# A change to a kernel

A Trainium2 kernel in raw Bass. Each change is traced through the code before it is run; then its result is given, and at the end why.

## The inputs

From the reference program:

~~~python
kernel_name = 'mk_flamingo_gated_d2_seqx_r4_48b796'
~~~

The reference program's inputs, by name, type and shape:

~~~text
x: float32 [32, 128, 256]
ctx_1024: float32 [32, 128, 256]
mask_1x1xSxS2_bk0: bool [1, 1, 128, 128]
g_xattn: float32 [2]
g_ffn: float32 [2]
L0_xattn_Wt: float32 [128, 128]
L0_xattn_Wp: float32 [128, 128]
L0_xattn_Wg: float32 [128, 128]
L0_xattn_Wz: float32 [8, 16, 16]
L0_xattn_gamma: float32 [128]
L0_xattn_beta: float32 [128]
L0_ffn_w_router: float32 [256, 8]
L0_ffn_wi: float32 [8, 256, 1024]
L0_ffn_wo: float32 [8, 1024, 256]
L1_xattn_Wq: float32 [256, 1024]
L1_xattn_Wk: float32 [256, 1024]
L1_xattn_Wv: float32 [256, 1024]
L1_xattn_Wo: float32 [1024, 256]
L1_xattn_rel_bias: float32 [16, 32]
L1_ffn_gate_w: float32 [16, 256]
L1_ffn_e_bias: float32 [16]
L1_ffn_gate_proj: float32 [16, 128, 256]
L1_ffn_up_proj: float32 [16, 128, 256]
L1_ffn_down_proj: float32 [16, 256, 128]
L1_ffn_shared_gate_w: float32 [128, 256]
L1_ffn_shared_up_w: float32 [128, 256]
L1_ffn_shared_down_w: float32 [256, 128]
~~~

## The kernel

This version passes the check below. Parts that the changes do not touch are left out, as marked.

~~~python
from contextlib import ExitStack
import numpy as np
import concourse.bass as bass
from concourse import mybir
F32 = mybir.dt.float32
F32R = mybir.dt.float32r
BF16 = mybir.dt.bfloat16
I32 = mybir.dt.int32
ALU = mybir.AluOpType
ACT = mybir.ActivationFunctionType
AX = mybir.AxisListType
P = 128
B, S, D = 32, 128, 256
# ... lines 14 to 17 left out
E0, F0, CAP = 8, 1024, 160
HALVES = 2
TILES = B // HALVES
SLOTS = P
REST = CAP - SLOTS
SIZES = (SLOTS, SLOTS, HALVES * REST)
STARTS = (0, SLOTS, 2 * SLOTS)
PARTS = len(SIZES)
# ... lines 26 to 53 left out
    def sb(self, name, shape, dt=F32):
        return self.ctx.enter_context(self.nc.sbuf_tensor(f"{self.tag}_{name}", shape, dt, side=self.side))
# ... lines 56 to 59 left out
def setup(nc, A, C):
    with ExitStack() as ctx:
# ... lines 62 to 67 left out
        def _(sp):
            sp.dma_start(graw[:, 0:2], A["g_xattn"].rearrange("(a n) -> a n", a=1).to_broadcast((P, 2))).then_inc(gates_in, 16)
            sp.dma_start(graw[:, 2:4], A["g_ffn"].rearrange("(a n) -> a n", a=1).to_broadcast((P, 2))).then_inc(gates_in, 16)
# ... lines 71 to 95 left out
def mix(nc, A, C, X2, XN, held):
    STEPS, NB = B // 4, 4
    W = NB * D
    with ExitStack() as ctx:
        m = Space(nc, ctx, "mix")
        sb, ps, sem = m.sb, m.ps, m.sem
# ... lines 102 to 307 left out
        def _(dve):
            dve.wait_ge(wz_in, 32)
            nc.vector.scalar_tensor_tensor(bdz[:].rearrange("p (g o) -> p g o", g=GROUPS), C["gsum"][:].rearrange("p (g o) -> p g o", g=GROUPS), float(GROUP),
                                           wz[:].unsqueeze(1).to_broadcast([P, GROUPS, GROUP]), ALU.mult, ALU.mult).then_inc(bdz_up, 1)
# ... lines 312 to 394 left out
                c(nc.vector.reciprocal(rs2[:], sd2[:]))
                nc.vector.scalar_tensor_tensor(mr2[:], mv2[:, :, 0], -1.0, rs2[:], ALU.mult, ALU.mult).then_inc(rs2_ready, 1)
                c.end()
            pair, last_back = over_steps(front, back)
            with dve.Fori(1, STEPS // 2) as h:
                pair(h)
            last_back()
            logits(STEPS - 1)
            dve.wait_ge(lg_copied, STEPS)
        @block.tensor
        def _(pe):
            pe.sem_inc(p_done, 2)
            pe.sem_inc(l_done, 1)
            pe.wait_ge(bdz_up, 1)
            nc.tensor.matmul(psS[:, 0:P], wt[:], bdz[:], start=True, stop=True).then_inc(w2_made, 1)
            held.bias_product(pe, psT)
            pe.wait_ge(w_split, 1)
            def products(n, p, h):
                def into(out, k, high, low, done):
                    for half in range(W // 512):
                        r = slice(half * 512, half * 512 + 512)
                        last = product(pe, out[:, r], (wh[:, k, :], wl[:, k, :]), (high[:, p, r], low[:, p, r]), True, True)
                    last.then_inc(done, 1)
                pe.wait_ge(lo_ready, n * 2 + 1)
                pe.wait_ge(gs_ready, n + 1)
                into(psG, 1, ch, cl, g_done)
                pe.wait_ge(w_ready, n + 1)
                into(psU, 2, ch, cl, u_done)
                pe.wait_ge(lo_ready, n * 2 + 2)
                pe.wait_ge(p_used, n + 1)
                into(psP, 0, xh, xl, p_done)
            def group_sums(n):
                pe.wait_ge(q_ready, n + 1)
                nc.tensor.matmul(psS[:, 0:3 * NB], C["gsum"][:], q[:].rearrange("p a b -> p (a b)"), start=True, stop=True).then_inc(s_ready, 1)
            def back(n, p, h, ahead):
                group_sums(n)
                if not isinstance(n, int) or n >= 1:
                    logits(n - 1)
                if ahead:
                    products(*ahead)
                pe.wait_ge(xn2_ready, n + 1)
                if not isinstance(n, int) or n >= 1:
                    pe.wait_ge(lg_copied, n)
                for r in range(KD):
                    pe.wait_ge(t_used, n * 2 + (r + 1))
                    for j in range(NB):
                        last = nc.tensor.transpose(psT[:, j * P:(j + 1) * P], xn[:, p, j * D + r * P:j * D + (r + 1) * P], C["ident"][:])
                    last.then_inc(t_done, 1)
            def logits(n):
                pe.wait_ge(t_used, n * 2 + 3)
                for j in range(NB):
                    for r in range(KD):
                        last = nc.tensor.matmul(psT[:, j * E0:(j + 1) * E0], xt[:, r * NB + j, :], wr[:, r, :],
                                                start=(r == 0), stop=(r == KD - 1))
                last.then_inc(l_done, 1)
            pair, last_back = over_steps(products, back)
            with pe.Fori(1, STEPS // 2) as h:
                pair(h)
            last_back()
            logits(STEPS - 1)
def first_of(v, link, values, best, rank, work, top, mask):
    n = values.shape[-1]
    link(v.tensor_tensor(work, values, best.unsqueeze(2).to_broadcast(values.shape), ALU.is_equal))
    link(v.tensor_tensor(work, work, rank.unsqueeze(1).to_broadcast(values.shape), ALU.mult))
    link(v.tensor_reduce(top, work, AX.X, ALU.max))
    return v.tensor_tensor(mask, work, top.unsqueeze(2).to_broadcast(values.shape), ALU.is_equal)
def load_expert(eng, A, raw, e, k):
    blocks = (KD, F0 // P)[k]
    return eng.dma_start(raw[:, k].rearrange("p (k f) -> p k f", k=blocks), A[("wi", "wo")[k]][bass.ds(e, 1)].rearrange("a (k p) f -> p (a k) f", p=P))
def route(nc, A, C, raw):
    NI = HALVES * 2 * TILES
    MK = HALVES * E0 * 2 * TILES
    V = 5
    with ExitStack() as ctx:
        m = Space(nc, ctx, "route")
        sb, ps, sem = m.sb, m.ps, m.sem
        lg = C["logits0"]
        mx = sb("mx", [P, B])
        pr = sb("pr", [P, B, E0])
        sm = sb("sm", [P, B])
# ... lines 475 to 481 stand in the diff
        reset = sb("reset", [P, HALVES * E0, 2 * TILES])
# ... lines 483 to 499 stand in the diff
        ix = sb("ix", [SLOTS, PARTS, E0])
        psC, psN = ps("psC", [P, MK]), ps("psN", [P, MK])
        psTab = ps("psTab", [SLOTS, PARTS, E0 * V])
        iotas, l_sub, e_up, mk_up, counted, hot, tabled, step = (sem(n) for n in ("iotas", "l_sub", "e_up", "mk_up", "counted", "hot", "tabled", "step"))
        raw_in = sem("raw_in")
        block = ctx.enter_context(nc.Block(no_gpsimd_drain=True))
        @block.gpsimd
        def _(pool):
            small = dict(allow_small_or_imprecise_dtypes=True)
            nc.gpsimd.iota(rank[:], [[-1, E0]], base=E0, channel_multiplier=0, **small)
            nc.gpsimd.iota(place[:], [[1, CAP]], base=0, channel_multiplier=0, **small)
            nc.gpsimd.iota(tileno[:], [[TILES, HALVES], [0, 2], [1, TILES]], base=1, channel_multiplier=0, **small)
            nc.gpsimd.iota(rowno[:], [[0, 1]], base=0, channel_multiplier=1, **small)
            nc.gpsimd.iota(free[:], [[0, 1]], base=DUMMY, channel_multiplier=1, **small)
            nc.gpsimd.iota(nfree[:], [[0, 1]], base=-DUMMY - P, channel_multiplier=-1, **small)
# ... lines 515 to 520 stand in the diff
        def _(sp):
            sp.sem_clear(C["spent_first"])
            sp.sem_clear(C["spent"])
            for k in range(2):
                load_expert(sp, A, raw, 0, k).then_inc(raw_in, 16)
            sp.wait_ge(raw_in, 32)
        @block.scalar
        def _(act):
            act.wait_ge(l_sub, 1)
            nc.scalar.activation(pr[:], pr[:], ACT.Exp).then_inc(e_up, 1)
        @block.tensor
        def _(pe):
            pe.wait_ge(mk_up, 1)
            flat = mk[:].rearrange("p h e k t -> p (h e k t)")
            nc.tensor.matmul(psC[:], C["tri"][:], flat, start=True, stop=True)
            nc.tensor.matmul(psN[:], C["ones"][:], flat, start=True, stop=True).then_inc(counted, 1)
            for h in range(HALVES):
                for out, slots in ((psTab[:, h, :], slice(0, SLOTS)), (psTab[h * REST:(h + 1) * REST, HALVES, :], slice(SLOTS, CAP))):
                    for i in range(2 * TILES):
                        if slots.start == 0 and i % TILES == 0:
# ... lines 541 to 547 stand in the diff
            link = Chain(dve, step, 0)
            bc = lambda a: a.unsqueeze(2).to_broadcast([P, B, E0])
            v = nc.vector
            dve.wait_ge(iotas, 2)
            link(v.tensor_reduce(mx[:], lg[:], AX.X, ALU.max))
            v.tensor_tensor(pr[:], lg[:], bc(mx[:]), ALU.subtract).then_inc(l_sub, 1)
            dve.wait_ge(e_up, 1)
            link(v.tensor_reduce(sm[:], pr[:], AX.X, ALU.add))
            link(v.reciprocal(sm[:], sm[:]))
            link(v.tensor_tensor(pr[:], pr[:], bc(sm[:]), ALU.mult))
            link(v.tensor_reduce(best[:, 0, :], pr[:], AX.X, ALU.max))
            link(first_of(v, link, pr[:], best[:, 0, :], rank[:], work[:], top[:], mask[:, 0]))
            link(v.scalar_tensor_tensor(rows(p2), rows(mask[:, 0]), -2.0, rows(pr), ALU.mult, ALU.add))
            link(v.tensor_reduce(best[:, 1, :], p2[:], AX.X, ALU.max))
            link(first_of(v, link, p2[:], best[:, 1, :], rank[:], work[:], top[:], mask[:, 1]))
            for k in range(2):
                for h in range(HALVES):
                    last = v.tensor_copy(mk[:, h, :, k, :], mask[:, k, h * TILES:(h + 1) * TILES, :].rearrange("p t e -> p e t"))
            last.then_inc(mk_up, 1)
            for k in range(2):
                last = v.tensor_copy(gk[:, :, k, :], best[:, k, :].rearrange("p (h t) -> p h t", h=HALVES))
            link(last)
            g = gk[:].rearrange("p h k t -> p (h k t)")
            link(v.tensor_copy(parts[:, 0], g))
            link(v.tensor_tensor(rest[:, 0], g, parts[:, 0], ALU.subtract))
            link(v.tensor_copy(parts[:, 1], rest[:, 0]))
            link(v.tensor_tensor(rest[:, 1], rest[:, 0], parts[:, 1], ALU.subtract))
            v.tensor_copy(val[:, 0], tileno[:].rearrange("p h k t -> p (h k t)"))
            v.tensor_copy(val[:, 1], rowno[:].to_broadcast([P, NI]))
            v.tensor_copy(val[:, 2:4], parts[:, 0:2])
            link(v.tensor_copy(val[:, 4], rest[:, 1]))
# ... lines 579 to 586 stand in the diff
            link(v.tensor_tensor_scan(upto[:], reset[:].rearrange("p a b -> p (a b)"), tot[:], 0.0, ALU.mult, ALU.add))
            link(v.tensor_tensor(upto[:], upto[:], tot[:], ALU.subtract))
            flat = pos[:].rearrange("p h e k t -> p (h e k t)")
            link(v.scalar_tensor_tensor(flat, psC[:], -1.0, upto[:], ALU.add, ALU.add))
            link(v.tensor_tensor(flat, flat, mk[:].rearrange("p h e k t -> p (h e k t)"), ALU.mult))
            for h in range(HALVES):
                last = v.tensor_reduce(posk[:, h].rearrange("p k t -> p (k t)"), pos[:, h].rearrange("p e k t -> p (k t) e"), AX.X, ALU.add)
            link(last)
# ... lines 595 to 612 stand in the diff
    NF = F0 // P
    with ExitStack() as ctx:
        m = Space(nc, ctx, "experts")
        sb, ps, sem = m.sb, m.ps, m.sem
        wih = sb("wih", [P, 2, KD, F0], F32R)
        wil = sb("wil", [P, 2, KD, F0], F32R)
        woh = sb("woh", [P, 2, NF, D], F32R)
        wol = sb("wol", [P, 2, NF, D], F32R)
        row_in, row_out = (sb(n, [SLOTS, 2, PARTS], I32) for n in ("row_in", "row_out"))
        xg = sb("xg", [SLOTS, 2, PARTS, D])
        xth = sb("xth", [P, 2, KD, N], F32R)
        xtl = sb("xtl", [P, 2, KD, N], F32R)
        hh = sb("hh", [P, NF, N], F32R)
        hl = sb("hl", [P, NF, N], F32R)
        yt = sb("yt", [P, KD, N])
        yg = sb("yg", [SLOTS, 2, PARTS, D])
        psX = [ps(f"psX{k}", [P, 512]) for k in range(KD)]
        psH = [ps(f"psH{k}", [P, 512]) for k in range(4)]
        psY = ps("psY", [SLOTS, PARTS, D])
        w_in = [sem("wi_in"), sem("wo_in")]
        w_hi, w_lo, row_in_up, row_out_up = (sem(n) for n in ("w_hi", "w_lo", "row_in_up", "row_out_up"))
        gathered = [sem(f"gathered{p}") for p in range(2)]
        added = C["added"]
        xt_done, x_hi, x_lo, h_done, h_hi, h_lo, y_done, yt_up, y_turned, y_up = (
            sem(n) for n in ("xt_done", "x_hi", "x_lo", "h_done", "h_hi", "h_lo", "y_done", "yt_up", "y_turned", "y_up"))
        block = ctx.enter_context(nc.Block(no_gpsimd_drain=True))
        PAIRS_OF = E0 // 2
        def over(eng, body):
            body(0, 0, 0)
            body(1, 1, 0)
            with eng.Fori(1, PAIRS_OF - 1) as h:
                body(h * 2, 0, h)
                body(h * 2 + 1, 1, h)
            body(E0 - 2, 0, PAIRS_OF - 1)
        def later(e, first):
            return not isinstance(e, int) or e >= first
        @block.sync
        def _(sp):
            def load(e, p, h):
                for k in range(2):
                    sp.wait_ge(w_lo, e * 2 + (k + 1))
                    load_expert(sp, A, raw, e, k).then_inc(w_in[k], 16)
            for k in range(2):
                sp.sem_inc(w_in[k], 16)
            load(1, 1, 0)
            with sp.Fori(1, PAIRS_OF - 1) as h:
                load(h * 2, 0, h)
                load(h * 2 + 1, 1, h)
            load(E0 - 2, 0, PAIRS_OF - 1)
            load(E0 - 1, 1, PAIRS_OF - 1)
        @block.gpsimd
        def _(pool):
            def rows_of(e, to, up):
                nc.gpsimd.tensor_copy(to, C["slot_row"][:, bass.ds(e, 1), :].rearrange("p e a -> p (e a)")).then_inc(up, 1)
                pool.wait_ge(up, e + 1)
            def gather(e, p):
                pool.wait_ge(xt_done, e + 1)
                rows_of(e, row_in[:, p], row_in_up)
                stand(pool, C)
                for a in range(PARTS):
                    nc.gpsimd.indirect_dma_start(out=xg[0:SIZES[a], p, a, :], out_offset=None, in_=XN,
                                                 in_offset=bass.IndirectOffsetOnAxis(ap=row_in[0:SIZES[a], p, a:a + 1], axis=0)).then_inc(gathered[p], 16)
            def add(e, p, h):
                if later(e, 1):
                    pool.wait_ge(added[1 - p], (h + p) * 16 * PARTS)
                rows_of(e, row_out[:, p], row_out_up)
                pool.wait_ge(y_up, e + 2)
                stand(pool, C)
                for a in range(PARTS):
                    nc.gpsimd.indirect_dma_start(out=X2, out_offset=bass.IndirectOffsetOnAxis(ap=row_out[0:SIZES[a], p, a:a + 1], axis=0),
                                                 in_=yg[0:SIZES[a], p, a, :], in_offset=None, compute_op=ALU.add).then_inc(added[p], 16)
            gather(0, 0)
            gather(1, 1)
            def body(e, p, h):
                if not isinstance(e, int) or e + 2 < E0:
                    gather(e + 2, p)
                add(e, p, h)
            over(pool, body)
            add(E0 - 1, 1, PAIRS_OF - 1)
        @block.scalar
        def _(act):
# ... lines 694 to 714 left out
            def weigh(e, p, h):
                act.wait_ge(y_turned, e + 1)
                if later(e, 2):
                    act.wait_ge(added[p], h * 16 * PARTS)
                for a in range(PARTS):
                    n = SIZES[a]
# ... lines 721 to 768 left out
        def _(pe):
            pe.sem_inc(y_done, 2)
            pe.sem_inc(xt_done, 2)
            def turn(e, p, h):
                pe.wait_ge(gathered[p], (h + 1) * 16 * PARTS)
                if later(e, 2):
                    pe.wait_ge(yt_up, e - 1)
                for k in range(KD):
                    for a in range(PARTS):
                        last = nc.tensor.transpose(psX[k][:, STARTS[a]:STARTS[a] + SIZES[a]], xg[0:SIZES[a], p, a, k * P:(k + 1) * P], C["ident"][0:SIZES[a], 0:SIZES[a]])
# ... lines 779 to 799 left out
            def turn_back(e):
                pe.wait_ge(yt_up, e + 1)
                pe.wait_ge(y_up, e + 1)
                for a in range(PARTS):
                    for k in range(KD):
                        last = nc.tensor.transpose(psY[0:SIZES[a], a, k * P:(k + 1) * P], yt[:, k, STARTS[a]:STARTS[a] + SIZES[a]], C["ident"][:])
# ... lines 806 to 831 left out
class AttendHeld:
# ... lines 833 to 840 left out
    def stage(self, m):
# ... lines 842 to 847 left out
        self.mask = m.sb("mask", [P, P])
# ... lines 849 to 851 left out
    def load_small(self, eng):
# ... lines 853 to 855 left out
        eng.dma_start(self.mask8[:], A["mask"]).then_inc(self.mask_in, 16)
# ... lines 857 to 878 left out
    def store_bias(self, sp):
        sp.wait_ge(self.vb_up, 1)
        sp.dma_start(self.VB, self.vb[:].unsqueeze(1).to_broadcast([HEADS, P, 2 * P])).then_inc(self.vb_out, 16)
# ... lines 882 to 888 left out
    def make_mask(self, pool):
        nc = self.nc
        pool.wait_ge(self.mask_in, 16)
        nc.gpsimd.tensor_copy(self.mask[:], self.mask8[:]).then_inc(self.bias_up, 1)
        pool.wait_ge(self.bias_up, 1)
        nc.gpsimd.tensor_scalar(self.mask[:], self.mask[:], -1.0, -LOWEST, ALU.add, ALU.mult).then_inc(self.bias_up, 1)
        pool.wait_ge(self.bias_up, 2)
    def mask_bias(self, pool, g):
        pool.wait_ge(self.bias_in, 16 * 2 * UNITS)
        flat = self.bias[:, g].rearrange("p (a k) -> p a k", k=P)
        self.nc.gpsimd.tensor_tensor(flat, flat, self.mask[:].unsqueeze(1).to_broadcast([P, UH, P]), ALU.add).then_inc(self.bias_up, 1)
# ... lines 900 to 921 left out
class Router:
# ... lines 923 to 935 left out
        self.before, self.running = m.sb("before", [P, E1 * MOST]), m.sb("running", [P, E1])
# ... lines 937 to 947 left out
        self.link = None
# ... lines 949 to 952 left out
    def load_consts(self, sp):
        sp.dma_start(self.gw[:], self.A["gwT"].rearrange("(k p) e -> p k e", p=P)).then_inc(self.gw_in, 16)
        sp.dma_start(self.eb[:], self.A["ebias"].rearrange("(a n) -> a n", a=1).to_broadcast((P, E1))).then_inc(self.gw_in, 16)
    def make_consts(self, pool):
# ... lines 957 to 963 left out
        nc.gpsimd.affine_select(out=self.below[:], in_=self.below[:], compare_op=ALU.is_gt, fill=0.0,
# ... lines 965 to 977 left out
    def store_fill(self, sp, q, kind):
# ... lines 979 to 983 left out
        sp.dma_start(rows_[:, :, 0:D], self.xn[:, 0, :].unsqueeze(1).to_broadcast([P, E1, D])).then_inc(self.filled, 16)
# ... lines 985 to 990 left out
    def load_row(self, sp, c, t, r):
# ... lines 992 to 996 left out
        sp.dma_start(self.row[:, r, :, 0:D], self.XH[b * P:(b + 1) * P, :].unsqueeze(1).to_broadcast([P, 2, D])).then_inc(self.row_in[r], 16)
# ... lines 998 to 1051 left out
    def squash(self, dve, c):
        n = CHUNKS[c][1]
        v, link = self.nc.vector, self.link
# ... lines 1055 to 1062 left out
        link(v.tensor_tensor(tmp, score, self.eb[:].unsqueeze(1).to_broadcast([P, n, E1]), ALU.add))
    def rank_groups(self, dve, c):
        n = CHUNKS[c][1]
        v, link = self.nc.vector, self.link
# ... lines 1067 to 1083 left out
        mine, other = gs.unsqueeze(3).to_broadcast([P, n, NG, NG]), gs.unsqueeze(2).to_broadcast([P, n, NG, NG])
        v.tensor_tensor(more, other, mine, ALU.is_gt)
        link(v.tensor_tensor(same, other, mine, ALU.is_equal))
        link(v.tensor_tensor(same, same, self.below[:].unsqueeze(1).to_broadcast([P, n, NG, NG]), ALU.mult))
# ... lines 1088 to 1090 left out
        link(v.scalar_tensor_tensor(grouped, gm.unsqueeze(3).to_broadcast([P, n, NG, NPG]), 1.5, grouped, ALU.is_lt, ALU.mult))
# ... lines 1092 to 1094 left out
    def choose_experts(self, dve, c):
        n = CHUNKS[c][1]
        v, link = self.nc.vector, self.link
# ... lines 1098 to 1103 left out
        fourth = self.high8[:, 0:n, TOP - 1:TOP].to_broadcast([P, n, E1])
        v.tensor_tensor(same, tmp, fourth, ALU.is_equal)
        link(v.tensor_tensor(more, tmp, fourth, ALU.is_gt))
        link(v.tensor_reduce(few, more, AX.X, ALU.add))
        link(v.tensor_tensor_scan(rows(upto), rows(self.first[:, 0:n, :]), rows(same), 0.0, ALU.mult, ALU.add))
        link(v.tensor_tensor(upto, upto, few.unsqueeze(2).to_broadcast([P, n, E1]), ALU.add))
        link(v.scalar_tensor_tensor(same, upto, TOP + 0.5, same, ALU.is_lt, ALU.mult))
        link(v.tensor_tensor(sel, more, same, ALU.add))
    def weigh_chosen(self, dve, c, gate):
        n = CHUNKS[c][1]
        v, link = self.nc.vector, self.link
# ... lines 1115 to 1121 left out
        link(v.tensor_tensor(work, work, few.unsqueeze(2).to_broadcast([P, n, E1]), ALU.mult))
        link(v.tensor_scalar(work, work, 2.5, gate, ALU.mult, ALU.mult))
    def count_within(self, dve, c):
        n, q = CHUNKS[c][1], PART_OF[c]
        v, link = self.nc.vector, self.link
# ... lines 1127 to 1129 left out
        mask, before = et(self.s1), et(self.before)
        link(v.tensor_copy(mask, sel.rearrange("p t e -> p e t")))
        link(v.tensor_tensor_scan(rows(before), self.ones[:, 0:E1 * n], rows(mask), 0.0, ALU.mult, ALU.add))
        link(v.tensor_tensor(self.others[:], before[:, :, 0], mask[:, :, 0], ALU.subtract))
        if c and PART_OF[c - 1] == q:
            link(v.tensor_tensor(self.others[:], self.others[:], self.running[:], ALU.subtract))
        link(v.tensor_tensor(before, before, self.others[:].unsqueeze(2).to_broadcast([P, E1, n]), ALU.subtract))
        v.tensor_copy(self.running[:], before[:, :, n - 1])
        link(v.tensor_tensor_scan(rows(upto), rows(self.first[:, 0:n, :]), rows(sel), 0.0, ALU.mult, ALU.add))
        v.tensor_tensor(before, before, mask, ALU.subtract).then_inc(self.masks_up, 1)
        dve.wait_ge(self.masks_up, c + 1)
    def weigh_choices(self, dve, c):
        n = CHUNKS[c][1]
        v, link = self.nc.vector, self.link
# ... lines 1144 to 1147 left out
        for a in range(TOP):
            link(v.scalar_tensor_tensor(parts[a % 2], nth, float(a + 1), work, ALU.is_equal, ALU.mult))
# ... lines 1150 to 1155 left out
    def place(self, dve, c, counts, free):
        n = CHUNKS[c][1]
        v, link = self.nc.vector, self.link
# ... lines 1159 to 1161 left out
        v.tensor_tensor(slot, at, self.ebase[:, PART_OF[c], :].unsqueeze(1).to_broadcast([P, n, E1]), ALU.add).then_inc(free, 1)
    def index(self, dve, c):
        n = CHUNKS[c][1]
        v, link = self.nc.vector, self.link
# ... lines 1166 to 1169 left out
        for a in range(TOP):
            link(v.scalar_tensor_tensor(work[a % 2], nth, float(a + 1), slot, ALU.is_equal, ALU.mult))
# ... lines 1172 to 1196 left out
def attend(nc, A, C, held, X2, acc, stat3, R):
# ... lines 1198 to 1201 left out
    with ExitStack() as ctx:
        m_ = Space(nc, ctx, "attend")
        sb, ps, sem = m_.sb, m_.ps, m_.sem
# ... lines 1205 to 1295 left out
        def _(pool):
            def normed(c, i):
# ... lines 1298 to 1307 left out
                nc.gpsimd.tensor_tensor(R.xn[:], acc[:, b:b + 2, :], R.mv[:, 2 * i:2 * i + 2, 0:1].to_broadcast(shape), ALU.subtract).then_inc(R.ln_step, 1)
                pool.wait_ge(R.ln_step, k + 1)
                nc.gpsimd.tensor_tensor(R.xn[:], R.xn[:], R.rs[:, 2 * i:2 * i + 2].unsqueeze(2).to_broadcast(shape), ALU.mult).then_inc(R.ln_up, 1)
# ... lines 1311 to 1428 left out
        def _(dve):
# ... lines 1430 to 1461 left out
            def normed(b, g):
                dve.wait_ge(e_up, unit((b, g)))
                soft(v.reciprocal(rc[:, g], sm[:, g]))
                v.tensor_tensor(s[:, g], s[:, g], rc[:, g].unsqueeze(2).to_broadcast([P, UH, P]), ALU.mult).then_inc(p_up, 1)
# ... lines 1466 to 1490 left out
            def placed(half):
                c = half.counted
                if c is not None:
                    bank = bank_of(COUNT_ROWS, c)
                    used(dve, COUNT_ROWS, c)
                    R.place(dve, c, psJ[bank], j_free[bank])
# ... lines 1497 to 1684 left out
def moe(nc, A, C, R, acc, stat3, out):
    NX, NY, NR, NT, NS, NM = 6, 5, 3, 2, 4, 8
    N = 2 * P
    with ExitStack() as ctx:
        m = Space(nc, ctx, "moe")
        sb, ps, sem = m.sb, m.ps, m.sem
# ... lines 1691 to 1781 left out
        def _(sp):
# ... lines 1783 to 1805 left out
            def load_row(h):
# ... lines 1807 to 1811 left out
                sp.dma_start(row[:, h % NS, :, 0:D], R.XH[b * P:(b + 1) * P, :].unsqueeze(1).to_broadcast([P, 2, D])).then_inc(row_in[h % NS], 16)
# ... lines 1813 to 1987 left out
        def _(dve):
# ... lines 1989 to 2024 left out
            def counts(q):
# ... lines 2026 to 2031 left out
                two = lambda x: x.unsqueeze(2).to_broadcast([P, 2, E1])
                v.scalar_tensor_tensor(bound[:], cnt[:], float(1 - P), R.ebase[:, q, :], ALU.add, ALU.add)
                link(v.tensor_tensor(over128, cnt[:].unsqueeze(2).to_broadcast([P, E1, n]), steps128[:, 0:n].unsqueeze(1).to_broadcast([P, E1, n]), ALU.is_gt))
                link(v.tensor_reduce(need[:], over128, AX.X, ALU.add))
                link(v.tensor_tensor_scan(ends[:], C["ones"][:, 0:E1], need[:], 0.0, ALU.mult, ALU.add))
                every = ends[:].unsqueeze(1).to_broadcast([P, 2, E1])
# ... lines 2038 to 2041 left out
                v.tensor_scalar(e_in[:], e_of[:], float(E1 - 1), None, ALU.min)
                link(v.tensor_tensor(off[:], mine[:], start[:], ALU.subtract))
                link(v.tensor_scalar(off[:], off[:], 1.0, float(P), ALU.add, ALU.mult))
                link(v.scalar_tensor_tensor(work[:], upto[:], float(512 * P), bound[:].unsqueeze(1).to_broadcast([P, 2, E1]), ALU.mult, ALU.add))
                v.tensor_reduce(end_of[:], work[:], AX.X, ALU.min)
                link(v.scalar_tensor_tensor(off[:], e_of[:], float(REGION[q]), off[:], ALU.mult, ALU.add))
                if q:
                    r_ready(dve, ("table", q - 1))
                v.scalar_tensor_tensor(col[:, 0, 0:1], e_in[:, 0:1], float(E1), e_in[:, 1:2], ALU.mult, ALU.add)
# ... lines 2051 to 2053 left out
                v.tensor_tensor(spread, C["ident"][0:64, 0:64].unsqueeze(1).to_broadcast([64, 2, 64]), again[0:64, :].unsqueeze(2).to_broadcast([64, 2, 64]), ALU.mult).then_inc(col_up, 1)
            def tables(q):
                r_ready(dve, ("table", q))
                v.tensor_copy(table[0:1, q], psR[0:1, 0:3 * 64].rearrange("p (a j) -> p a j", a=3)).then_inc(table_up, 1)
                v.tensor_scalar(aside[:, q].rearrange("p j s -> p s j"), psR[:, 3 * 64:5 * 64].rearrange("p (s j) -> p s j", s=2), lane[:], float(R.answer_rows[q]), ALU.is_gt, ALU.mult).then_inc(aside_up, 1)
# ... lines 2059 to 2078 left out
            for j in range(PAIRS_ALL + 2):
# ... lines 2080 to 2113 left out
                if j == placed_at:
                    r_ready(dve, "places")
                    R.place(dve, LAST, psR, r_free)
# ... lines 2117 to 2207 left out
def gated_mix__experts__attend__gated_experts(nc, A, out):
    X2, XN = (nc.dram_tensor(n, (ROWS, D), F32, kind="Internal").ap() for n in ("x2_rows", "xn_rows"))
    VB = nc.dram_tensor("bias_by_distance", (HEADS, P, 2 * P), F32, kind="Internal").ap()
    with ExitStack() as ctx:
# ... lines 2212 to 2216 left out
        C["added"], C["parts"] = [m.sem(f"added{p}") for p in range(2)], PARTS
        late = ctx.enter_context(ExitStack())
        kept = Sorted(nc)
        with ExitStack() as while_held:
            held = AttendHeld(nc, while_held, A, VB)
            with ExitStack() as layer:
# ... lines 2223 to 2226 left out
                C["slot_row"] = m0.sb("slot_row", [SLOTS, E0, PARTS], I32)
                C["slot_weight"] = m0.sb("slot_weight", [SLOTS, E0, PARTS])
# ... lines 2229 to 2240 left out
def layouts(i):
# ... lines 2242 to 2249 left out
    arrays = {
# ... lines 2251 to 2257 left out
        "mask": np.asarray(i["mask_1x1xSxS2_bk0"]).reshape(S, S),
# ... lines 2259 to 2272 left out
~~~

## The check

Each version is built for the chip and then run in the instruction-level simulator with its race detector on. The run must end, and the outputs must be finite and agree with the reference within bounds. A version can fail by a data race, a semaphore race, a deadlock, NaN or inf, wrong values, a read of memory that it has not written, or a refusal by the build. The simulator fills memory that was never written with NaN and refuses most reads of bytes that still belong to an earlier tile.

## Change 1, to the kernel above

~~~diff
--- before.py
+++ after.py
@@ -475,7 +475,7 @@
         best = sb("best", [P, 2, B])
         work = sb("work", [P, B, E0])
         top = sb("top", [P, B])
-        mask = sb("mask", [P, 2, B, E0])
+        mask = sb("mask", [P, 2, B, E0], BF16)
         p2 = sb("p2", [P, B, E0])
         rank = sb("rank", [P, E0])
         mk = sb("mk", [P, HALVES, E0, 2, TILES])
@@ -483,17 +483,17 @@
         tot = sb("tot", [P, MK])
         upto = sb("upto", [P, MK])
         pos = sb("pos", [P, HALVES, E0, 2, TILES])
-        posk = sb("posk", [P, HALVES, 2, TILES])
+        posk = sb("posk", [P, HALVES, 2, TILES], BF16)
         parts = sb("parts", [P, 3, NI], BF16)
         rest = sb("rest", [P, 2, NI])
         gk = sb("gk", [P, HALVES, 2, TILES])
         tileno = sb("tileno", [P, HALVES, 2, TILES])
         rowno = sb("rowno", [P, 1])
         val = sb("val", [P, V, NI], BF16)
-        rhs = sb("rhs", [P, NI, E0, V], BF16)
-        place = sb("place", [P, CAP])
+        rhs = sb("rhs", [P, NI, V, E0], BF16)
+        place, place16 = sb("place", [P, CAP]), sb("place16", [P, CAP], BF16)
         onehot = sb("onehot", [P, NI, CAP], BF16)
-        tab = sb("tab", [SLOTS, PARTS, E0, V])
+        tab = sb("tab", [SLOTS, PARTS, V, E0])
         free = sb("free", [SLOTS, 1])
         nfree = sb("nfree", [SLOTS, 1])
         f = sb("f", [SLOTS, PARTS, E0])
@@ -515,6 +515,7 @@
             nc.gpsimd.memset(tab[:], 0.0)
             nc.gpsimd.memset(reset[:], 1.0).then_inc(iotas, 1)
             pool.wait_ge(iotas, 1)
+            nc.gpsimd.tensor_copy(place16[:], place[:])
             nc.gpsimd.memset(reset[:, :, 0:1], 0.0).then_inc(iotas, 1)
             pool.wait_ge(iotas, 2)
         @block.sync
@@ -541,7 +542,7 @@
                             pe.wait_ge(hot, h * 2 + i // TILES + 1)
                         n = h * 2 * TILES + i
                         last = nc.tensor.matmul(out, onehot[:, n, slots],
-                                                rhs[:, n].rearrange("p e v -> p (e v)"), start=(i == 0), stop=(i == 2 * TILES - 1))
+                                                rhs[:, n].rearrange("p v e -> p (v e)"), start=(i == 0), stop=(i == 2 * TILES - 1))
             last.then_inc(tabled, 1)
         @block.vector
         def _(dve):
@@ -579,8 +580,8 @@
             for h in range(HALVES):
                 r = slice(h * 2 * TILES, (h + 1) * 2 * TILES)
                 for n in range(V):
-                    last = v.tensor_tensor(rhs[:, r, :, n], mk[:, h].rearrange("p e k t -> p (k t) e"),
-                                           val[:, n, r].unsqueeze(2).to_broadcast([P, 2 * TILES, E0]), ALU.mult)
+                    last = v.tensor_tensor(rhs[:, r, n, :].rearrange("p (k t) e -> p k t e", k=2), mask[:, :, h * TILES:(h + 1) * TILES, :],
+                                           val[:, n, r].rearrange("p (k t) -> p k t", k=2).unsqueeze(3).to_broadcast([P, 2, TILES, E0]), ALU.mult)
             link(last)
             dve.wait_ge(counted, 1)
             link(v.tensor_copy(tot[:], psN[:]))
@@ -595,18 +596,18 @@
             pk = posk[:].rearrange("p h k t -> p (h k t)")
             for c in range(4):
                 r = slice(c * NI // 4, (c + 1) * NI // 4)
-                v.tensor_tensor(onehot[:, r], place[:].unsqueeze(1).to_broadcast([P, NI // 4, CAP]),
+                v.tensor_tensor(onehot[:, r], place16[:].unsqueeze(1).to_broadcast([P, NI // 4, CAP]),
                                 pk[:, r].unsqueeze(2).to_broadcast([P, NI // 4, CAP]), ALU.is_equal).then_inc(hot, 1)
             dve.wait_ge(tabled, 1)
-            v.tensor_copy(tab[:, 0:HALVES].rearrange("p a e v -> p a (e v)"), psTab[:, 0:HALVES])
-            link(v.tensor_copy(tab[0:SIZES[2], HALVES].rearrange("p e v -> p (e v)"), psTab[0:SIZES[2], HALVES]))
-            v.tensor_scalar(f[:], tab[:, :, :, 0], 0.0, None, ALU.is_gt)
-            link(v.scalar_tensor_tensor(ix[:], tab[:, :, :, 0], float(P), tab[:, :, :, 1], ALU.mult, ALU.add))
+            v.tensor_copy(tab[:, 0:HALVES].rearrange("p a v e -> p a (v e)"), psTab[:, 0:HALVES])
+            link(v.tensor_copy(tab[0:SIZES[2], HALVES].rearrange("p v e -> p (v e)"), psTab[0:SIZES[2], HALVES]))
+            v.tensor_scalar(f[:], tab[:, :, 0, :], 0.0, None, ALU.is_gt)
+            link(v.scalar_tensor_tensor(ix[:], tab[:, :, 0, :], float(P), tab[:, :, 1, :], ALU.mult, ALU.add))
             link(v.tensor_scalar(f[:], f[:], nfree[:], free[:], ALU.mult, ALU.add))
             link(v.tensor_tensor(ix[:], ix[:], f[:], ALU.add))
             link(v.tensor_copy(C["slot_row"][:].rearrange("p e a -> p a e"), ix[:]))
-            link(v.tensor_tensor(f[:], tab[:, :, :, 4], tab[:, :, :, 3], ALU.add))
-            link(v.tensor_tensor(f[:], f[:], tab[:, :, :, 2], ALU.add))
+            link(v.tensor_tensor(f[:], tab[:, :, 4, :], tab[:, :, 3, :], ALU.add))
+            link(v.tensor_tensor(f[:], f[:], tab[:, :, 2, :], ALU.add))
             link(v.tensor_scalar(C["slot_weight"][:].rearrange("p e a -> p a e"), f[:], C["gate"][0:SLOTS, 2:3], None, ALU.mult))
 def experts(nc, A, C, X2, XN, raw):
     N = sum(SIZES)
~~~

### Trace

1. The hunks, in order.
   - `mask` [P, 2, B, E0] becomes BF16.
   - `posk` becomes BF16. `rhs` goes from (NI, E0, V) to (NI, V, E0). `place16` [P, CAP] BF16 is new. `tab` goes from (E0, V) to (V, E0).
   - Pool gains `tensor_copy(place16[:], place[:])` between the wait on `iotas` 1 and the second memset of `reset`.
   - The table matmul flattens `rhs[:, n]` as `p (v e)`.
   - The `rhs` build reads `mask` in place of `mk` and writes `rhs[:, r, n, :]`.
   - `onehot` is built from `place16` and the BF16 `posk`; the reads of `tab` take `v` before `e`.
   No semaphore or PSUM shape changes: `psTab` stays [SLOTS, PARTS, 40].

2. `mask` in BF16. It is written by the last line of `first_of`, `v.tensor_tensor(mask, work, top..., ALU.is_equal)`, which gives 0 or 1, both exact in BF16. It is read by `scalar_tensor_tensor(rows(p2), rows(mask[:, 0]), -2.0, rows(pr), ...)` and by the copies into `mk`. The Trainium skill states that VectorE computes in fp32 and converts stream elements, so a BF16 input beside an F32 one gives the same p2. `mk` stays F32, so the operands of the counting matmuls keep their dtype. The values do not move.

3. Pool: is `place` complete when `place16` reads it, and is `place16` complete when VectorE reads it? The iota of `place` comes before `memset(reset[:], 1.0).then_inc(iotas, 1)`, and `pool.wait_ge(iotas, 1)` stands before the copy. The Trainium skill describes each Q7 core as strict FIFO, with completion requiring all eight cores, so the memset's completion covers the iota. The copy stays within each core's own partitions. After it, `memset(reset[:, :, 0:1], 0.0).then_inc(iotas, 1)` brings `iotas` to 2 once each core has passed the copy. VectorE's `dve.wait_ge(iotas, 2)` therefore orders the read. `place` counts 0 to 159, all exact in BF16. Closed by the FIFO and that wait.

4. The `rhs` build, shapes with TILES = 16. For h = 0, r = 0:32 and the output `rhs[:, 0:32, n, :]` splits to [P, 2, 16, 8], with element steps 640, 40, 1. Input 0, `mask[:, :, 0:16, :]`, is [P, 2, 16, 8] with steps 256, 8, 1. Input 1, `val[:, n, 0:32]`, splits into k = 2 and t = 16 and is broadcast over 8. For h = 1 the tiles are 16:32 and r = 32:64, inside NI = 64.
   Does the element order agree? The old source, `mk[:, h, e, k, t]`, was copied from `mask[:, k, h*16 + t, e]`, and row n of `rhs` is h*32 + k*16 + t in both forms. Yes.
   Is a pattern of three free dims legal for `tensor_tensor`? The router's `other`, `gs.unsqueeze(2).to_broadcast([P, n, NG, NG])`, is one that cannot be merged, in the same instruction. Each of the three patterns here also merges to two free dims.

5. Ordering of that read. `mask[:, 1]` is written inside `link(first_of(...))` and `mask[:, 0]` inside the link before it; several linked instructions follow before the build. `val` closes on `link(v.tensor_copy(val[:, 4], rest[:, 1]))`. Nothing writes `mask` later in the printed lines. The body of `Chain` is left out; its placement around these writes is printed.

6. Matmul and evacuation. `rhs[:, n]` as `p (v e)` is 40 contiguous BF16 columns against `onehot` BF16, into the same 40 columns of `psTab`. The copies write `tab[:, 0:2]` as `p a (v e)`, and 32 rows of part 2 likewise (REST = 32, SIZES[2] = 64, so `tab[0:64, 2]`). `tab[:, :, 0, :]` is tile number as [128, 3, 8], `tab[:, :, 1, :]` is row, and 2 to 4 are the gate parts. Each former `[:, :, :, n]` is rewritten, none missed. Rows 64 to 127 of part 2 hold the memset's zeros, since `tab[:]` is cleared whole.

7. `posk` in BF16: are the slot positions still exact? A position is `(psC - 1 + upto) * mk`, up to 32 * 128 = 4096 in principle. BF16 holds integers to 256 exactly, which covers 0 to 159. A larger position rounds to at least 256 and matches nothing in `place16`. The comparison for `onehot` thus gives the same result, and the value question closes.

8. Who writes the BF16 `posk`, and with what instruction? The unchanged line is
   `last = v.tensor_reduce(posk[:, h].rearrange("p k t -> p (k t)"), pos[:, h].rearrange("p e k t -> p (k t) e"), AX.X, ALU.add)`.
   Before the change its output was F32. Now it is an add-reduction over E0 = 8 elements whose output is BF16. That is the case named by the check's low-precision accumulation. The sum has only one nonzero term, but a builder check goes by op and output dtype, not by the data.
   Is there a printed exemption around it? The iotas carry `allow_small_or_imprecise_dtypes=True`, which covers only themselves. The reduce has no flag, and no context manager stands around the loop over h. The other printed add-reductions in `route` write `sm`, which has the default F32. Whether some left-out line sets a kernel-wide permission cannot be seen; the Trainium skill does not say how the builder treats this.

9. Correction of scope for step 2: the `is_equal` outputs to BF16 `mask` and `onehot`, and the copies to `place16`, are elementwise and accumulate nothing, so step 8's question does not reach them. The matmuls accumulate in F32 `psTab`. Only the reduce into `posk` is affected.

10. Space: `mask` loses 1024 bytes per partition (512 elements, 4 to 2 bytes), `posk` loses 128, and `place16` adds 320. Net use falls.

11. Weighing. Layout, order, exactness and synchronisation all hold. The remaining place is `tensor_reduce(posk..., ALU.add)` into BF16 with no printed permission, which would be met when the kernel is built, before any simulation. The forecast is a refusal by the build for low-precision accumulation. If an unseen kernel-wide permission exists, nothing else found here would stop a pass.

Verdict before the run: the build refuses it (chance of passing: 33 in 100).

### Result

The version was refused by the build.

~~~text
ValueError: Not accumulating in float32! This might be a precision bug. Fix or silence `with nc.allow_low_precision(reason=...):`
  line 2271, in kernel: gated_mix__experts__attend__gated_experts(nc, A, out)
  line 2232, in gated_mix__experts__attend__gated_experts: route(nc, A, C, raw)
  line 547, in route: @block.vector
  line 594, in _: last = v.tensor_reduce(posk[:, h].rearrange("p k t -> p (k t)"), pos[:, h].rearrange("p e k t -> p (k t) e"), AX.X, ALU.add)
~~~

## Trying a fix

Step 8 found this fault: line 594 of the message is the `tensor_reduce` with `ALU.add` into the BF16 `posk`. The repair keeps that sum in F32 and rounds it by a linked elementwise copy into a BF16 tile for `onehot`. No other printed add-reduction has BF16 output.

~~~diff
--- before.py
+++ after.py
@@ -484,5 +484,5 @@
         upto = sb("upto", [P, MK])
         pos = sb("pos", [P, HALVES, E0, 2, TILES])
-        posk = sb("posk", [P, HALVES, 2, TILES], BF16)
+        posk, posk16 = sb("posk", [P, HALVES, 2, TILES]), sb("posk16", [P, HALVES, 2, TILES], BF16)
         parts = sb("parts", [P, 3, NI], BF16)
         rest = sb("rest", [P, 2, NI])
@@ -594,5 +594,6 @@
                 last = v.tensor_reduce(posk[:, h].rearrange("p k t -> p (k t)"), pos[:, h].rearrange("p e k t -> p (k t) e"), AX.X, ALU.add)
             link(last)
-            pk = posk[:].rearrange("p h k t -> p (h k t)")
+            link(v.tensor_copy(posk16[:], posk[:]))
+            pk = posk16[:].rearrange("p h k t -> p (h k t)")
             for c in range(4):
                 r = slice(c * NI // 4, (c + 1) * NI // 4)
~~~

The reduce now writes F32, so the refused form is gone. The copy follows `link(last)` and is itself linked before `onehot` reads it. Positions 0 to 159 stay exact in BF16, and larger ones still match nothing. The extra tile adds 256 bytes per partition, less than `mask` gave back. The remaining risks are a fixed step count in the left-out `Chain` and a simulator fault that the refusal hid; both look small. Chance of passing: 90 in 100.

The patched version passed the check.

The pass confirms that the add-reduction into BF16 was the fault. The patch cures it for the check; the patched version was not run on a chip. It gives up only the BF16 output of the reduce and adds one linked copy. "The extra tile adds 256 bytes" is false: `posk16` takes 128, and F32 `posk` another 128. "No other printed add-reduction has BF16 output" guesses at left-out lines for `few` and `need`.

## Why change 1 failed

The builder judges an add-reduction by operation and output dtype, before any value exists. The rule comes from its refusal. Before the change the default F32 of `posk` kept the line legal. At most one of the E0 = 8 terms is nonzero, because `pos` was multiplied by `mk`, yet that does not help. An elementwise copy to BF16 sums nothing, so the rule does not reach it.

On a chip. The build refuses this version, so no program exists and nothing reaches a chip.

The trace in hindsight. The forecast was right. Step 8 decided it: it went back to the unchanged reduce and asked what the new dtype of `posk` does there. The guess left open there, a kernel-wide permission in left-out lines, is settled by the refusal: none was in force at that line.

Step 5 is false in "`mask[:, 0]` inside the link before it": the links for `p2` and `best[:, 1, :]`, and three inside `first_of`, stand between; the order still holds. Step 7's "A larger position rounds to at least 256" fails for 160 to 255, which stay exact and match nothing either. Step 6's "32 rows of part 2" is false: the copy into `tab[0:SIZES[2], HALVES]` takes 64 rows, REST = 32 for each half, as its own bracket says. Step 8's "the case named by the check's low-precision accumulation" has no support: the printed check names only a refusal by the build. Its "no context manager stands around the loop over h" is too wide: `with ExitStack() as ctx:` in `route` encloses the loop, though no printed line enters a low-precision permission there.

The patched version keeps the remaining hunks, so the doubts about `place16`, the `rhs` layout and the BF16 `mask` are settled for the check.

To carry over. When a change narrows a buffer's dtype, find every instruction that writes it, unchanged lines included, and check whether one is an add-reduction that now outputs BF16 without `allow_low_precision`. Even values that are all exact in BF16 would not satisfy this builder check.
